# A change to a kernel

A Trainium2 kernel in raw Bass. Each change is traced through the code before it is run; then its result is given, and at the end why.

## The inputs

The reference program's inputs, by name, type and shape:

~~~text
L0_attn_x: float32 [4, 512, 128]
L0_attn_W_dq: float32 [64, 128]
L0_attn_W_uq: float32 [128, 64]
L0_attn_W_dkv: float32 [64, 128]
L0_attn_W_uk: float32 [128, 64]
L0_attn_W_uv: float32 [128, 64]
L0_attn_W_o: float32 [128, 128]
L0_ffn_router_w: float32 [128, 8]
L0_ffn_w0_kernel: float32 [8, 128, 688]
L0_ffn_w1_kernel: float32 [8, 128, 688]
L0_ffn_wo_kernel: float32 [8, 688, 128]
L1_attn_Wq: float32 [128, 128]
L1_attn_Wk: float32 [128, 128]
L1_attn_Wv: float32 [128, 128]
L1_attn_Wo: float32 [128, 128]
L1_attn_bo: float32 [128]
L1_ffn_Wr1: float32 [128, 32]
L1_ffn_br1: float32 [32]
L1_ffn_Wr2: float32 [32, 8]
L1_ffn_br2: float32 [8]
L1_ffn_Ws1: float32 [128, 512]
L1_ffn_bs1: float32 [512]
L1_ffn_Ws2: float32 [512, 128]
L1_ffn_bs2: float32 [128]
L1_ffn_We1: float32 [8, 128, 512]
L1_ffn_be1: float32 [8, 512]
L1_ffn_We2: float32 [8, 512, 128]
L1_ffn_be2: float32 [8, 128]
~~~

## The kernel

This version passes the check below. Parts that the changes do not touch are left out, as marked.

~~~python
from contextlib import ExitStack
import concourse.bass as bass
from concourse import mybir
F32 = mybir.dt.float32
F32R = mybir.dt.float32r
BF16 = mybir.dt.bfloat16
ALU = mybir.AluOpType
ACT = mybir.ActivationFunctionType
AX = mybir.AxisListType.X
P = 128
BATCH, SEQ, C = 4, 512, 128
TOK = BATCH * SEQ
TILES = TOK // P
# ... lines 14 to 16 left out
G, E = 8, 8
GTOK = TOK // G
CAP = (int(2.0 * GTOK / E) + 3) // 4 * 4
HID0 = 688
HCH = -(-HID0 // P)
HP = 8 * -(-HID0 // (8 * HCH))
HSZ = [min(HP, HID0 - HP * c) for c in range(HCH)]
# ... lines 24 to 31 stand in the diff
E1 = E + 1
RH = C // 4
# ... lines 34 to 89 left out
    def step(self, ins):
        self.need(self.mark(ins))
# ... lines 92 to 103 left out
def program(nc, a, const, out):
    ctx = ExitStack()
    with ctx:
        where = {}
        def sb(name, shape, dt=F32):
            where[name] = -(-nc.sbuf_base // 32) * 32
            return ctx.enter_context(nc.sbuf_tensor(name, shape, dt))
        def over(name, under, skip, shape, dt):
            return nc.alloc_sbuf_tensor_at(name, shape, dt, offset=where[under] + skip)
        def sem(name):
            return ctx.enter_context(nc.semaphore(name))
        def sems(phase, names):
            return {n: sem(f"{phase}_{n}") for n in names.split()}
        K = sb("consts", [P, CONST_N])
        def const_part(name, rows=P):
            lo, hi = CONST_AT[name]
            return K[0:rows, lo:hi]
        IDENT, IOTA = const_part("ident"), const_part("iota")
# ... lines 122 to 127 stand in the diff
        mask_qk_b = sb("mask_qk_b", [P, P], BF16)
        mask_kq_b = sb("mask_kq_b", [P, P], BF16)
        ones = sb("ones", [1, P])
        X = sb("X", [P, TILES, C])
        normed = sb("normed", [P, 2 * TOK])
        XN = normed[:, 0:TOK].rearrange("p (t c) -> p t c", t=TILES)
        XT = normed[:, TOK:2 * TOK]
# ... lines 135 to 144 left out
        lg, ex, raw, eq, key, m1, rest, m2, tmp8 = [te("r_" + n) for n in
                                                   "lg ex raw eq key m1 rest m2 tmp8".split()]
        m1_b, m1c_b, m2_b = te("r_m1b", BF16), te("r_m1cb", BF16), te("r_m2b", BF16)
        top, sm, rs, km, gate1, gate2, slot1, slot2 = [tt("t_" + n) for n in
                                                                   "top sm rs km gate1 gate2 slot1 slot2".split()]
        w1t, w2t, e2t, dent = [tt("t_" + n) for n in "w1 w2 e2 den".split()]
        rw = sb("rw", [P, E])
        warena = sb("warena", [P, max(2 * (2 * HID0 + HCH * C), E1 * HID1)])
        aarena = sb("aarena", [P, max(10 * SEQ, E1 * HID1)], F32R)
        at = [(2 * HID0 + HCH * C) * n for n in range(2)]
# ... lines 155 to 170 stand in the diff
        br1c = sb("br1c", [RH, 1])
        wr2 = sb("wr2", [RH + 1, E])
# ... lines 173 to 175 left out
        d1 = sb("d1", [P, E1, ICH, C])
        u1l = over("u1_low", "u1", 0, [P, E1, HID1], F32R)
# ... lines 178 to 196 left out
        awk, at = {}, 0
        for n, rows, cols in (("dq", KVL, C), ("uq", C, KVL), ("dkv", KVL, C), ("uk", C, KVL), ("uv", C, KVL),
                              ("o", C, C), ("q1", C, C), ("k1", C, C), ("v1", C, C), ("o1", C, C),
                              ("uqT", KVL, C), ("woT0", C, C), ("mqT", C, C), ("keffT", KVL, C), ("veff", KVL, C), ("be1_rows", E1 * ICH, P), ("be2_rows", E1, C)):
# ... lines 201 to 212 left out
        qk_hi = aarena[:, 8 * SEQ:10 * SEQ].rearrange("p (k q) -> p k q", k=2)
        mx = sb("mx", [P, 2, QT, 4])
        nm = sb("nm", [4, 2, SEQ], F32R)
        vtok = XN
        va = [eo_f[:, 512 * n:512 * n + 512].rearrange("p (t r v) -> p t r v", t=QT, r=4) for n in range(4)]
        pt = wide_part(0, QT * 4 * SEQ).rearrange("p (s r q) -> p s r q", s=QT, r=4)
        osb = eo_f[:, 4 * 512:5 * 512]
# ... lines 220 to 226 stand in the diff
        sc_t = eo_f[:, 1536:1536 + 4 * NH * NH].rearrange("p (s q k) -> p s q k", s=4, q=NH)
        pr_t = eo_f[:, 2560:2560 + 4 * NH * NH].rearrange("p (s q k) -> p s q k", s=4, q=NH)
        hmax, hsum, hrec = [sb(n, [P, 4, NH]) for n in ("hmax", "hsum", "hrec")]
        pvs = sb("pvs", [P, 2, NH, HD])
        heads_d = nc.dram_tensor("heads_d", (BATCH, NH, SEQ, HD), F32).ap()
        orec = sb("orec", [P, 16])
        otmp = sb("otmp", [P, 16, HD])
        prepared = [(uqT, KVL, C), (woT0, C, C), (wq_rep[:, :, 0:3, :], C, C), (mqT, C, C), (keffT, KVL, C), (veff, KVL, C),
                    (wk_rep[:, :, 0:3, :], C, C), (wv[:, :], C, C)] + \
                   [(wqkv[:, C * n:C * n + C], C, C) for n in range(3)] + \
                   [(woT1[:, :], C, C), (be1c[:, :, :].rearrange("p e c -> p (e c)"), P, E1 * ICH), (be2c[:, :], P, E1)]
        repeated = (2, 6)
        pairs = [ctx.enter_context(nc.psum_tensor(f"banks{n}", [P, 2, 512], F32)) for n in range(4)]
        B = [pairs[n // 2][:, n % 2, :] for n in range(8)]
        x_in, ident_in, const_in, aw_in, f0_in, f1_in, consts_up, zeros_up, x_out = [
            sem(n) for n in "x_in ident_in const_in aw_in f0_in f1_in consts_up zeros_up x_out".split()]
        vec_self, act_self, pool_self = sem("vec_self"), sem("act_self"), sem("pool_self")
# ... lines 244 to 252 stand in the diff
        MX = "qkv_ps qkv prod max sub ex pv_free pv o o_out rows ot_ps ot out_ps x"
        PH = [sems("f0a", F0), sems("at0", AT), sems("f0b", F0),
              sems("f1a", F1), sems("at1", MX), sems("f1b", F1)]
        for half, s in enumerate(PH):
# ... lines 257 to 274 left out
        def nm_dmas(eng, s, units):
            for u, j in units:
                eng.wait_ge(s["nm"], u + 1)
# ... lines 278 to 281 left out
        def _(sp):
            sp.dma_start(IDENT, const[:, 0:P]).then_inc(ident_in, 16)
            xv = a["L0_attn_x"].rearrange("b (t p) c -> p (b t) c", p=P)
            for q in range(4):
                sp.dma_start(X[:, 4 * q:4 * q + 4, :], xv[:, 4 * q:4 * q + 4, :]).then_inc(x_in, 16)
            sel_at, _ = CONST_AT["sel"]
            sp.dma_start(K[:, P:sel_at], const[:, P:sel_at]).then_inc(const_in, 16)
            sp.dma_start(K[0:VW, sel_at:], const[0:VW, sel_at:]).then_inc(const_in, 16)
            sp.dma_start(rw[:, :], a["L0_ffn_router_w"]).then_inc(f0_in, 16)
            for n, name in (("dq", "L0_attn_W_dq"), ("uq", "L0_attn_W_uq"), ("dkv", "L0_attn_W_dkv"),
                            ("uk", "L0_attn_W_uk"), ("uv", "L0_attn_W_uv"), ("o", "L0_attn_W_o"),
                            ("q1", "L1_attn_Wq"), ("k1", "L1_attn_Wk"), ("v1", "L1_attn_Wv"), ("o1", "L1_attn_Wo")):
                sp.dma_start(awk[n], a[name]).then_inc(aw_in, 16)
            sp.dma_start(bo_r[:, :], a["L1_attn_bo"].rearrange("(o c) -> o c", o=1)).then_inc(aw_in, 16)
            f1 = "L1_ffn_"
            sp.dma_start(be1_rows[0:E * ICH, :], a[f1 + "be1"].rearrange("e (c p) -> (e c) p", p=P)).then_inc(aw_in, 16)
            sp.dma_start(be1_rows[E * ICH:E1 * ICH, :], a[f1 + "bs1"].rearrange("(c p) -> c p", p=P)).then_inc(aw_in, 16)
            sp.dma_start(be2_rows[0:E, :], a[f1 + "be2"]).then_inc(aw_in, 16)
            sp.dma_start(be2_rows[E:E + 1, :], a[f1 + "bs2"].rearrange("(o c) -> o c", o=1)).then_inc(aw_in, 16)
            sp.dma_start(wr1[:, :], a[f1 + "Wr1"]).then_inc(f1_in, 16)
# ... lines 302 to 324 stand in the diff
                    nm_dmas(sp, s, [(4 * i + 2 + n, (2 + n) % 4) for n in range(4)])
                nm_dmas(sp, s, [(14, 2), (15, 3)])
            def mixing(s):
                with sp.Fori(0, BATCH) as i:
                    for n in range(4):
                        sp.wait_ge(s["o"], 4 * i + n + 1)
# ... lines 331 to 333 left out
                    sp.wait_ge(s["o_out"], 64 * i + 64)
                    rows = heads_d[bass.ds(i, 1), :, :, :].rearrange("b h s d -> (b h s d)")
                    sp.dma_start(o_rows[:, bass.ds(4 * i, 4), :], rows.rearrange("(t p c) -> p t c", p=P, c=C))\
                      .then_inc(s["rows"], 16)
            experts(PH[0])
            sp.dma_start(u1[:, 0:E, :], a[f1 + "We1"].rearrange("e c i -> c e i")).then_inc(f1_in, 16)
            sp.dma_start(u1[:, E, :], a[f1 + "Ws1"]).then_inc(f1_in, 16)
            maxima(PH[1])
            sp.wait_ge(PH[0]["down"], E)
            experts(PH[2])
            sp.wait_ge(PH[2]["up"], HCH * E)
            for e in range(E):
                sp.dma_start(d1[:, e, :, :], a[f1 + "We2"][e].rearrange("(c p) o -> p c o", p=P)).then_inc(d1_in, 16)
            sp.dma_start(d1[:, E, :, :], a[f1 + "Ws2"].rearrange("(c p) o -> p c o", p=P)).then_inc(d1_in, 16)
            mixing(PH[4])
            for q in range(4):
                sp.wait_ge(PH[5]["x"], q + 1)
                sp.dma_start(out.rearrange("b (t p) c -> p (b t) c", p=P)[:, 4 * q:4 * q + 4, :],
                             X[:, 4 * q:4 * q + 4, :]).then_inc(x_out, 16)
            sp.wait_ge(x_out, 64)
        @block.gpsimd
        def _(pool):
# ... lines 356 to 359 left out
            pool.memset(wk_rep[:, :, :, :], 0.0)
            pool.memset(wpad[:, :, :], 0.0).then_inc(zeros_up, 1)
# ... lines 362 to 378 stand in the diff
                                     vtok[:, bass.ds(4 * b, 4), 4 * HD * j:4 * HD * (j + 1)]
                                     .rearrange("p t (r d) -> p t r d", r=4)).then_inc(s["va"], 1)
                pool.wait_ge(s["v"], 4)
                for j in range(4):
                    ins = pool.memset(va[j][:, :, :, :], 0.0)
                ch.step(ins)
                for j in range(4):
                    pool.memset(va[j][:, :, :, HD:HD + 1], 1.0)
                for j in range(4):
                    fill(0, j)
                with pool.Fori(0, 3) as i:
                    for j in range(4):
                        pool.wait_ge(s["pv"], 4 * i + j + 1)
                        fill(i + 1, j)
            def mixing(s):
                def products(u, j):
# ... lines 395 to 397 left out
                    pool.tensor_tensor(*head_products(u, j, NH - POOL_HEADS, NH), ALU.mult).then_inc(s["prod"], 1)
                def less_max(u, j):
                    pool.wait_ge(s["max"], u + 1)
                    m3 = hmax[:, j, :].unsqueeze(2).to_broadcast([P, NH, NH])
                    pool.tensor_tensor(sc_t[:, j, :, :], sc_t[:, j, :, :], m3, ALU.subtract).then_inc(s["sub"], 1)
                def weigh(u, j):
                    pool.wait_ge(s["ex"], u + 1)
# ... lines 405 to 410 left out
                def step(u, j, first=False, last=False):
                    if not last:
                        products(u + 1, (j + 1) % 4)
                    if not first:
                        weigh(u - 1, (j + 3) % 4)
                    less_max(u, j)
# ... lines 417 to 429 left out
            def split_weights():
                for n in range(SPLITS):
                    full, hi, lo = expert_weights(n)
                    pool.wait_ge(split_h, n + 1)
                    pool.tensor_tensor(lo, full, hi.bitcast(F32), ALU.subtract).then_inc(split_l, 1)
                pool.wait_ge(split_l, SPLITS)
            def mixture1(s):
                bias_row(s)
                for k in range(BLOCKS * ICH):
                    pool.wait_ge(s["silu"], k + 1)
                    pool.tensor_tensor(hid_l[:, k % RING, :], hid_f[:, k % RING, :],
                                       hid_h[:, k % RING, :].bitcast(F32), ALU.subtract).then_inc(s["rest_s"], 1)
                def add(i, e):
# ... lines 443 to 447 left out
                    pool.tensor_tensor(total if e == E - 1 else part, part, wout[:, e % 2, :], ALU.add).then_inc(s["sum"], 1)
                for e in range(1, E):
                    add(0, e)
                with pool.Fori(1, BLOCKS) as i:
# ... lines 452 to 461 stand in the diff
            mixture1(PH[5])
        @block.scalar
        def _(act):
# ... lines 465 to 470 left out
            def norm(s):
                for q in range(4):
                    act.wait_ge(ln["xt_ps"], BLOCKS * s["half"] + q + 1)
                    dst = XT if s["split"] is None else XTH
                    act.activation(dst[:, 512 * q:512 * q + 512], B[q % 2], ACT.Copy).then_inc(ln["xt"], 1)
            def high_weights(first, last):
                for n in range(first, last):
# ... lines 478 to 480 left out
                    act.activation(hi, full, ACT.Copy).then_inc(split_h, 1)
            def take(k):
                dst, rows, cols = prepared[k]
                act.wait_ge(prep_ps, k + 1)
                src = B[k % 2][0:rows, 0:cols]
                if k in repeated:
                    src = src.rearrange("p (h d) -> p h d", h=NH).unsqueeze(2).to_broadcast([P, NH, 3, HD])
                act.activation(dst, src, ACT.Copy).then_inc(prep_sb, 1)
            def mixture0(s, first):
                norm(s)
                act.wait_ge(s["shifted"], 1)
# ... lines 492 to 531 stand in the diff
                       .then_inc(s["eot"], 1)
                    if not first:
# ... lines 534 to 537 left out
            def mixture1(s):
# ... lines 539 to 543 left out
                act.wait_ge(s["shifted"], 1)
                act.activation(ex[:, :, :], lg[:, :, :], ACT.Exp).then_inc(s["ex"], 1)
                def hidden(k, ring, e, c, high):
                    act.wait_ge(s["up"], k + 1)
# ... lines 548 to 589 left out
                def step(u, j, base, do):
                    n = base
                    for x in range(8):
                        kt, rp = x // 2, x % 2
                        q0 = P * kt
                        act.wait_ge(s["st"], 8 * u + x + 1)
                        act.activation(pt[:, kt, 2 * rp:2 * rp + 2, q0:SEQ], pairs[1 + rp][:, :, q0:SEQ],
                                       ACT.Exp, scale=SCALE).then_inc(s["exp"], 1)
                        if x in (0, 4) and "a" in do:
                            hi(n, x // 4)
                            n += 1
                        if x == 1 and "o" in do:
                            act.wait_ge(s["pv"], u)
                            act.activation(osb, B[7], ACT.Copy).then_inc(s["os"], 1)
                        if x == 2 and "m" in do:
                            max_hi(n, u + 1, (j + 1) % 4)
                            n += 1
# ... lines 607 to 624 left out
            def mixing(s):
# ... lines 626 to 638 left out
                def turned(b):
# ... lines 640 to 670 left out
        def _(dve):
            ch = Chain(dve, vec_self)
            def bc(col, n=E):
                return col.unsqueeze(2).to_broadcast([P, TILES, n])
            def bce(row):
                return row.unsqueeze(1).to_broadcast([P, TILES, E])
            def tables():
# ... lines 678 to 683 stand in the diff
                dve.tensor_copy(mask_kq_b[:, :], const_part("mask_kq")).then_inc(consts_up, 1)
            parts = 0
            def norm_stats(t0, t1):
                nonlocal parts
# ... lines 688 to 694 left out
                dve.tensor_scalar(std[:, t0:t1], mv[:, t0:t1, 1], EPS, None, ALU.add).then_inc(ln["var"], 1)
# ... lines 696 to 707 left out
            def softmax(s, bank):
                dve.wait_ge(s["logits"], 1)
                lps = bank[:, 0:TILES * E].rearrange("p (t e) -> p t e", e=E)
                ch.step(dve.tensor_reduce(top[:, :], lps, AX, ALU.max))
                dve.tensor_tensor(lg[:, :, :], lps, bc(top[:, :]), ALU.subtract).then_inc(s["shifted"], 1)
                dve.wait_ge(s["ex"], 1)
# ... lines 714 to 724 left out
            def slots(ps, one_hot, slot):
                ch.step(dve.tensor_tensor(tmp8[:, :, :], ps, bce(SLOT0), ALU.add))
                ch.step(dve.tensor_tensor(tmp8[:, :, :], tmp8[:, :, :], one_hot[:, :, :], ALU.mult))
                return dve.tensor_reduce(slot[:, :], tmp8[:, :, :], AX, ALU.add)
            def mixture0(s, first):
                if first:
                    norm_stats(0, TILES)
                    norm_apply(0, TILES, parts)
                    tables()
                dve.sem_inc(s["hid"], 2)
                softmax(s, B[2])
                first_max(raw, gate1, m1)
# ... lines 737 to 793 stand in the diff
                        norm_apply(4 * q - 4, 4 * q, parts)
                    norm_stats(4 * q, 4 * q + 4)
                norm_apply(TILES - 4, TILES, parts)
# ... lines 797 to 802 left out
            def mixture1(s):
# ... lines 804 to 808 left out
                dve.tensor_tensor(e2t[:, :], gate2[:, :], gate1[:, :], ALU.subtract).then_inc(s["dlt"], 1)
# ... lines 810 to 832 left out
                def high(i, e):
                    k = (ICH * e + ICH - 1) % RING
                    dve.wait_ge(s["silu"], BLOCKS * ICH + E * ICH * i + ICH * (e + 1))
                    dve.tensor_copy(hid_h[:, k, :], hid_f[:, k, :]).then_inc(s["hi"], 1)
# ... lines 837 to 852 left out
                def block(i, first=False, last=False):
                    for e in range(E):
                        nxt = (i, e + 1) if e + 1 < E else (i + 1, 0)
                        more = e + 1 < E or not last
# ... lines 857 to 884 left out
            def attention(s):
# ... lines 886 to 897 left out
                def maxima(u, j, g):
                    r, blocks = MAXIMA[g]
                    dve.wait_ge(s["mx_ps"], NMAX * u + g + 1)
                    at = 0
# ... lines 902 to 919 left out
                def step(u, b, j, base, do):
                    n = base
                    for x in range(8):
                        if "b" in do:
                            maxima(u + 2, (j + 2) % 4, MAX_FIRST[x])
                        if x == 7 and "o" in do:
                            heads_add(n - 1, u - 1, b if j else b - 1, (j + 3) % 4)
                        if x in (1, 5) and "a" in do:
                            split(n, u + 3, (j + 3) % 4, x // 4)
                            n += 1
                        if x == 3 and "m" in do:
                            max_lo(n, u + 1, (j + 1) % 4)
                            n += 1
                        if x == 6 and "o" in do:
                            heads_out(n, u - 1)
                            n += 1
                        if "b" in do and x in MAX_SECOND:
                            maxima(u + 2, (j + 2) % 4, MAX_SECOND[x])
# ... lines 938 to 965 left out
            def mixing(s):
                def outputs(u, j):
                    dve.wait_ge(s["pv"], u + 1)
                    p4 = pvp[:, j % 2, :].rearrange("p (q d k) -> p q d k", q=NH, d=HD)
                    dve.tensor_reduce(pvs[:, j % 2, :, :], p4, AX, ALU.add).then_inc(s["pv_free"], 1)
# ... lines 971 to 975 left out
                def step(u, j, score=True, total=True, out=True):
                    summed = ch.n
                    if score:
                        dve.wait_ge(s["qkv"], u + 1)
                        made = ch.mark(dve.tensor_tensor(*head_products(u, j, 0, NH - POOL_HEADS), ALU.mult))
                    if out:
                        ch.need(summed)
                        inverse = ch.mark(dve.reciprocal(hrec[:, (j + 2) % 4, :], hsum[:, (j + 2) % 4, :]))
                        outputs(u - 2, (j + 2) % 4)
                    if score:
                        ch.need(made)
                        dve.wait_ge(s["prod"], u + 1)
                        p4 = prod[:, j % 2, :].rearrange("p (q k d) -> p q k d", q=NH, k=NH)
                        reduced = ch.mark(dve.tensor_reduce(sc_t[:, j, :, :], p4, AX, ALU.add))
                    if out:
                        ch.need(inverse)
                        divide(u - 2, (j + 2) % 4)
                    if score:
                        ch.need(reduced)
                        dve.tensor_reduce(hmax[:, j, :], sc_t[:, j, :, :], AX, ALU.max).then_inc(s["max"], 1)
                    if total:
                        dve.wait_ge(s["ex"], u)
                        ch.mark(dve.tensor_reduce(hsum[:, (j + 3) % 4, :], pr_t[:, (j + 3) % 4, :, :], AX, ALU.add))
# ... lines 999 to 1037 left out
        def _(pe):
# ... lines 1039 to 1049 left out
            def give(k):
                need, lhsT, rhs = gives[k]
                _, rows, cols = prepared[k]
# ... lines 1053 to 1072 left out
            def parts(out, wh, wl, xh, xl, start=True, stop=True):
                pe.matmul(out, wh, xh, start=start, stop=False)
                pe.matmul(out, wh, xl, start=False, stop=False)
                return pe.matmul(out, wl, xh, start=False, stop=stop)
            def mixture0(s, first):
# ... lines 1078 to 1082 left out
                    pe.wait_ge(ln["xt"], BLOCKS * s["half"] + t // 4 + 1)
                    ins = pe.matmul(B[2][:, E * t:E * t + E], xt_tile(t), rw[:, :], start=True, stop=True)
# ... lines 1085 to 1096 stand in the diff
                for k in range(2):
# ... lines 1098 to 1150 stand in the diff
                    for ep in range(EP):
                        ins = pe.transpose(B[g % 2][:, P * ep:P * ep + P], eo[:, g, 2 * ep:2 * ep + 2, :].rearrange("p e c -> p (e c)"), IDENT)
                    ins.then_inc(s["eot_ps"], 1)
                slots_turn(0)
                for g in range(G):
                    if g + 1 < G:
                        slots_turn(g + 1)
                    pe.wait_ge(s["eot"], g + 1)
# ... lines 1159 to 1166 left out
            def mixture1(s):
                norm(s)
                pe.wait_ge(split_l, EARLY + 1)
                for q in range(BLOCKS):
# ... lines 1171 to 1175 left out
                    parts(B[4 + q % 2][0:RH, :], wr1_h[:, :], wr1_l[:, :], XTH[:, cols], XTL[:, cols]).then_inc(s["h1_ps"], 1)
# ... lines 1177 to 1181 left out
                def up(k, block, e, c):
# ... lines 1183 to 1187 left out
                def down(bank, ring, e, c):
                    return parts(bank, d1h[:, e, c, :], d1l[:, e, c, :], hid_h[:, ring, :], hid_l[:, ring, :],
                                 start=(c == 0), stop=(c == ICH - 1))
# ... lines 1191 to 1248 left out
            def attention(s):
# ... lines 1250 to 1269 left out
                def rows(u, j, g):
# ... lines 1271 to 1274 left out
                    at = P * blocks[0]
# ... lines 1276 to 1278 left out
                    at = 0
# ... lines 1280 to 1411 left out
~~~

## The check

Each version is built for the chip and then run in the instruction-level simulator with its race detector on. The run must end, and the outputs must be finite and agree with the reference within bounds. A version can fail by a data race, a semaphore race, a deadlock, NaN or inf, wrong values, a read of memory that it has not written, or a refusal by the build. The simulator fills memory that was never written with NaN and refuses most reads of bytes that still belong to an earlier tile.

## Change 1, to the kernel above

~~~diff
--- before.py
+++ after.py
@@ -24,8 +24,9 @@
 SLOTS = E * CAP
 SPLITS0 = HCH // 2
 SPLIT_AT = {HCH - SPLITS0 + k: slice(2 * HP * k, min(2 * HP * (k + 1), HID0)) for k in range(SPLITS0)}
-TURN = [2, 4]
 OUT0 = [2, 3, 4, 7]
+DOWN0 = [4, 7]
+RING0 = 4
 EP = SLOTS // P
 HID1 = 512
 ICH = HID1 // P
@@ -122,6 +123,7 @@
         REV, SLOT0 = const_part("rev"), const_part("slot0")
         Q_LO, K_LO, K_ONE = const_part("q_lo"), const_part("k_lo"), const_part("k_one")
         ident_b = sb("ident_b", [P, P], BF16)
+        ident_r = sb("ident_r", [P, P], F32R)
         upper_b = sb("upper_b", [P, P], BF16)
         ones_b = sb("ones_b", [P, P], BF16)
         sel_b = sb("sel_b", [VW, E * P], BF16)
@@ -155,16 +157,19 @@
         w_f = [warena[:, o:o + 2 * HID0].rearrange("p (k h) -> p k h", k=2) for o in at]
         wo_s = [warena[:, o + 2 * HID0:o + 2 * HID0 + HCH * C].rearrange("p (c m) -> p c m", c=HCH) for o in at]
         wide = sb("wide", [P, TILES, SLOTS])
-        dsp = over("dsp", "aarena", 0, [P, 4, SLOTS], F32)
-        cmb = over("cmb", "aarena", 4 * 4 * SLOTS, [P, 4, SLOTS], F32)
-        cmb_tmp = over("cmb_tmp", "aarena", 4 * 8 * SLOTS, [P, 2, SLOTS], F32)
+        dsp = over("dsp", "aarena", 0, [P, 4, SLOTS], F32R)
+        gate_t = over("gate_parts", "aarena", 4 * 4 * SLOTS, [P, TILES, 2, E], F32R)
+        wo_h = over("wo_high", "aarena", 4 * (4 * SLOTS + 2 * TILES * E), [P, 2, HCH, C], F32R)
+        gate_s = sb("gate_s", [P, G, EP])
         ei = sb("ei", [P, E, G, CAP])
         eo = sb("eo", [P, G, E, CAP])
         ei_h = over("ei_high", "ei", 0, [P, E, G, CAP], F32R)
         w_h = sb("w_high", [P, 2, HID0], F32R)
         w_l = [over(f"w_low{n}", "warena", 4 * o, [P, 2, HID0], F32R) for n, o in enumerate(at)]
-        gel = normed[:, 0:2 * 512].rearrange("p (k s) -> p k s", k=2)
-        hid = normed[:, 2 * 512:(2 + HCH) * 512].rearrange("p (c s) -> p c s", c=HCH)
+        wo_l = [over(f"wo_low{n}", "warena", 4 * (o + 2 * HID0), [P, HCH, C], F32R) for n, o in enumerate(at)]
+        hid0_f = normed[:, 0:RING0 * 512].rearrange("p (c s) -> p c s", c=RING0)
+        hid0_l = over("hid0_low", "normed", 0, [P, RING0, 512], F32R)
+        hid0_h = over("hid0_high", "normed", 4 * RING0 * 512, [P, RING0, 512], F32R)
         wr1 = sb("wr1", [P, RH])
         wr1_h = sb("wr1_h", [P, RH], F32R)
         wr1_l = sb("wr1_l", [P, RH], F32R)
@@ -220,7 +225,7 @@
         prod = wide_part(0, 2 * NH * NH * HD).rearrange("p (s x) -> p s x", s=2)
         pvp = wide_part(4, 2 * NH * HD * NH).rearrange("p (s x) -> p s x", s=2)
         o_all = ei_f[:, 0:TOK].rearrange("p (t c) -> p t c", t=TILES)
-        o_T = sb("o_T", [P, 4 * P])
+        o_T = over("o_T", "nm", 0, [P, 4 * P], F32)
         o_rows = ei_f[:, TOK:2 * TOK].rearrange("p (t c) -> p t c", t=TILES)
         qk_t = eo_f[:, 0:4 * 2 * C].rearrange("p (s c) -> p s c", s=4)
         vT_t = eo_f[:, 1024:1024 + 4 * C].rearrange("p (s d h) -> p s d h", s=4, d=HD)
@@ -244,9 +249,8 @@
         prep_ps, prep_sb = sem("prep_ps"), sem("prep_sb")
         ln = sems("ln", "var std xn xt_ps xt xl")
         split_h, split_l, d1_in = sem("split_h"), sem("split_l"), sem("d1_in")
-        mx0 = sems("mx0", "w_in0 w_in1 wh wl el")
-        F0 = ("logits shifted ex m1 p1 m1c p2 gates disp disp_ps ei up gelu hid down eo cmb "
-              "eot_ps eot ct_ps ct out x")
+        mx0 = sems("mx0", "w_in0 w_in1 wo_in0 wo_in1 wh wl oh ol m1 p1 m1c p2 gates gt gs_ps gs ei el turned hh rest")
+        F0 = ("logits shifted ex disp disp_ps up gelu hid down eo eot_ps eot ct_ps ct out x")
         F1 = ("ones_row h1_ps h1 logits shifted ex dlt e2 wpad wt_ps wt wb_ps wb up silu hi rest_s rest down shared "
               "wout sum out x")
         AT = ("v_ps v va a_full a_hi a_free mx_ps mx nm_hi nm nm_dma st exp pv os heads")
@@ -302,23 +306,25 @@
             sp.dma_start(br1c[:, :], a[f1 + "br1"].rearrange("(p o) -> p o", o=1)).then_inc(f1_in, 16)
             sp.dma_start(wr2[0:RH, :], a[f1 + "Wr2"]).then_inc(f1_in, 16)
             sp.dma_start(wr2[RH:RH + 1, :], a[f1 + "br2"].rearrange("(o e) -> o e", o=1)).then_inc(f1_in, 16)
-            def load_expert(n, e):
-                e = bass.ds(e, 1)
-                sp.dma_start(w_f[n][:, 0, :], a["L0_ffn_w0_kernel"][e, :, :].rearrange("e m h -> m (e h)"))\
-                  .then_inc(mx0[f"w_in{n}"], 16)
-                sp.dma_start(w_f[n][:, 1, :], a["L0_ffn_w1_kernel"][e, :, :].rearrange("e m h -> m (e h)"))\
-                  .then_inc(mx0[f"w_in{n}"], 16)
-                wo = a["L0_ffn_wo_kernel"][e, :, :].rearrange("e h m -> (e h) m")
+            def load_up(n, e):
+                for k, w in enumerate(("w0", "w1")):
+                    sp.dma_start(w_f[n][:, k, :], a[f"L0_ffn_{w}_kernel"][bass.ds(e, 1), :, :].rearrange("e m h -> m (e h)"))\
+                      .then_inc(mx0[f"w_in{n}"], 16)
+            def load_out(n, e):
+                wo = a["L0_ffn_wo_kernel"][bass.ds(e, 1), :, :].rearrange("e h m -> (e h) m")
                 sp.dma_start(wo_s[n][0:HP, 0:HCH - 1, :], wo[0:HP * (HCH - 1), :].rearrange("(c p) m -> p c m", p=HP))\
-                  .then_inc(mx0[f"w_in{n}"], 16)
-                sp.dma_start(wo_s[n][0:HSZ[-1], HCH - 1, :], wo[HP * (HCH - 1):HID0, :]).then_inc(mx0[f"w_in{n}"], 16)
+                  .then_inc(mx0[f"wo_in{n}"], 16)
+                sp.dma_start(wo_s[n][0:HSZ[-1], HCH - 1, :], wo[HP * (HCH - 1):HID0, :]).then_inc(mx0[f"wo_in{n}"], 16)
             def experts(s):
                 for n in range(2):
-                    load_expert(n, n)
+                    load_up(n, n)
+                    load_out(n, n)
                 with sp.Fori(0, E // 2 - 1) as i:
                     for n in range(2):
+                        sp.wait_ge(s["up"], HCH * (2 * i + n + 1))
+                        load_up(n, 2 * i + n + 2)
                         sp.wait_ge(s["down"], 2 * i + n + 1)
-                        load_expert(n, 2 * i + n + 2)
+                        load_out(n, 2 * i + n + 2)
             def maxima(s):
                 nm_dmas(sp, s, [(0, 0), (1, 1)])
                 with sp.Fori(0, 3) as i:
@@ -362,17 +368,27 @@
             def first_low(s):
                 pool.wait_ge(mx0["wh"], SPLITS0 * (E * s["pass"] + 1))
                 pool.tensor_tensor(w_l[0][:, :, :], w_f[0], w_h[:, :, :].bitcast(F32), ALU.subtract).then_inc(mx0["wl"], SPLITS0)
-            def combine_rows(s):
-                pool.wait_ge(s["gates"], 1)
-                for t in range(TILES):
-                    if t >= 4:
-                        pool.wait_ge(s["ct_ps"], t - 3)
-                    for n, (sl, gate) in enumerate(((slot1, gate1), (slot2, gate2))):
-                        ins = pool.tensor_scalar(cmb_tmp[:, n, :], IOTA, sl[:, t:t + 1], gate[:, t:t + 1],
-                                                 ALU.is_equal, ALU.mult)
-                    ch.step(ins)
-                    pool.tensor_tensor(cmb[:, t % 4, :], cmb_tmp[:, 0, :], cmb_tmp[:, 1, :], ALU.add).then_inc(s["cmb"], 1)
-                    pool.wait_ge(s["cmb"], t + 1)
+            def low_parts(s):
+                def pair(i, last=False):
+                    for n in range(2):
+                        e = E * s["pass"] + 2 * i + n
+                        for k, (rows, c) in enumerate(((HP, slice(0, HCH - 1)), (HSZ[-1], slice(HCH - 1, HCH)))):
+                            pool.wait_ge(mx0["oh"], 2 * e + k + 1)
+                            pool.tensor_tensor(wo_l[n][0:rows, c, :], wo_s[n][0:rows, c, :], wo_h[0:rows, n, c, :].bitcast(F32),
+                                               ALU.subtract).then_inc(mx0["ol"], 1)
+                        tiles = wide[:, bass.ds(4 * i + 2 * n, 2), :].rearrange("p t (e s) -> p t e s", e=EP)
+                        g4 = gate_s[:, bass.ds(2 * i + n, 1), :].unsqueeze(3).to_broadcast([P, 2, EP, P])
+                        pool.tensor_tensor(tiles, tiles, g4, ALU.mult).then_inc(s["ct"], 1)
+                        if not (last and n == 1):
+                            for k, hc in enumerate(SPLIT_AT.values()):
+                                pool.wait_ge(mx0["wh"], SPLITS0 * (e + 1) + k + 1)
+                                pool.tensor_tensor(w_l[1 - n][:, :, hc], w_f[1 - n][:, :, hc], w_h[:, :, hc].bitcast(F32),
+                                                   ALU.subtract).then_inc(mx0["wl"], 1)
+                pool.wait_ge(mx0["gs"], s["pass"] + 1)
+                pool.wait_ge(mx0["turned"], TILES * (s["pass"] + 1))
+                with pool.Fori(0, E // 2 - 1) as i:
+                    pair(i)
+                pair(E // 2 - 1, last=True)
             def values(s):
                 def fill(b, j):
                     pool.tensor_copy(va[j][:, :, :, 0:HD],
@@ -452,10 +468,10 @@
                     for e in range(1, E):
                         add(i, e)
             first_low(PH[0])
-            combine_rows(PH[0])
+            low_parts(PH[0])
             values(PH[1])
             first_low(PH[2])
-            combine_rows(PH[2])
+            low_parts(PH[2])
             split_weights()
             mixture1(PH[3])
             mixing(PH[4])
@@ -492,40 +508,55 @@
                 act.activation(ex[:, :, :], lg[:, :, :], ACT.Exp).then_inc(s["ex"], 1)
                 if first:
                     act.wait_ge(zeros_up, 1)
-                act.wait_ge(mx0["w_in0"], 64 + 32 * E * s["pass"])
+                act.wait_ge(mx0["w_in0"], 32 + 16 * E * s["pass"])
                 act.activation(w_h[:, :, :], w_f[0], ACT.Copy).then_inc(mx0["wh"], SPLITS0)
                 for g in range(G):
                     act.wait_ge(s["disp_ps"], g + 1)
                     act.activation(ei_h[:, :, g, :], B[5 + g % 2].rearrange("p (e c) -> p e c", e=E), ACT.Copy)\
-                       .then_inc(s["ei"], 1)
+                       .then_inc(mx0["ei"], 1)
+                    for t in (2 * g, 2 * g + 1):
+                        act.wait_ge(s["ct_ps"], t + 1)
+                        act.activation(wide[:, t, :], B[2 + t % 2], ACT.Copy).then_inc(mx0["turned"], 1)
                     if first:
                         for k in range(2 * g, min(2 * g + 2, len(prepared))):
                             take(k)
-                act.sem_inc(s["eo"], 1)
+                act.sem_inc(s["eo"], 2)
                 if not first:
                     act.wait_ge(f1_in, 16 * F1_LOADS)
                     high_weights(0, EARLY)
-                def pair(i, last=False):
+                def outputs(i, n):
+                    act.wait_ge(s["down"], 2 * i + n + 1)
+                    act.activation(eo[:, :, bass.ds(2 * i + n, 1), :].rearrange("p g e c -> p g (e c)"),
+                                   B[DOWN0[n]].rearrange("p (g c) -> p g c", g=G), ACT.Copy).then_inc(s["eo"], 1)
+                def high(c, i, n, first, last):
+                    if c < 2:
+                        rows, cc = ((HP, slice(0, HCH - 1)), (HSZ[-1], slice(HCH - 1, HCH)))[c]
+                        if c == 0:
+                            act.wait_ge(mx0[f"wo_in{n}"], 32 * (i + 1) + 16 * E * s["pass"])
+                        act.activation(wo_h[0:rows, n, cc, :], wo_s[n][0:rows, cc, :], ACT.Copy).then_inc(mx0["oh"], 1)
+                    elif c == 2 and not (first and n == 0):
+                        outputs(i if n else i - 1, 1 - n)
+                    elif c in SPLIT_AT and not (last and n == 1):
+                        if c == min(SPLIT_AT):
+                            act.wait_ge(mx0[f"w_in{1 - n}"], 32 * (i + n + 1) + 16 * E * s["pass"])
+                        hc = SPLIT_AT[c]
+                        act.activation(w_h[:, :, hc], w_f[1 - n][:, :, hc], ACT.Copy).then_inc(mx0["wh"], 1)
+                def pair(i, first=False, last=False):
                     for n in range(2):
-                        more = not (last and n == 1)
                         for c in range(HCH):
                             m = HSZ[c]
                             k = 2 * HCH * i + HCH * n + c
+                            ring = (HCH * n + c) % RING0
                             act.wait_ge(s["up"], k + 1)
-                            act.wait_ge(s["hid"], k + 1)
-                            act.activation(gel[0:m, c % 2, :], B[c % 2][0:m, :], ACT.Gelu_apprx_tanh)\
-                               .then_inc(s["gelu"], 1)
-                            if more and c in SPLIT_AT:
-                                if c == min(SPLIT_AT):
-                                    act.wait_ge(mx0[f"w_in{1 - n}"], 64 * (i + n) + 64 + 32 * E * s["pass"])
-                                hc = SPLIT_AT[c]
-                                act.activation(w_h[:, :, hc], w_f[1 - n][:, :, hc], ACT.Copy).then_inc(mx0["wh"], 1)
-                        act.wait_ge(s["down"], 2 * i + n + 1)
-                        act.activation(eo[:, :, bass.ds(2 * i + n, 1), :].rearrange("p g e c -> p g (e c)"),
-                                       B[4].rearrange("p (g c) -> p g c", g=G), ACT.Copy).then_inc(s["eo"], 1)
-                with act.Fori(0, E // 2 - 1) as i:
+                            act.activation(hid0_f[0:m, ring, :], B[c % 2][0:m, :], ACT.Gelu_apprx_tanh).then_inc(s["gelu"], 1)
+                            high(c, i, n, first, last)
+                            act.wait_ge(s["hid"], k + 3)
+                            act.activation(hid0_h[0:m, ring, :], hid0_f[0:m, ring, :], ACT.Copy).then_inc(mx0["hh"], 1)
+                pair(0, first=True)
+                with act.Fori(1, E // 2 - 1) as i:
                     pair(i)
                 pair(E // 2 - 1, last=True)
+                outputs(E // 2 - 1, 1)
                 for g in range(G):
                     act.wait_ge(s["eot_ps"], g + 1)
                     act.activation(ei[:, g, :, :].rearrange("p a b -> p (a b)"), B[g % 2], ACT.Copy)\
@@ -678,6 +709,7 @@
                 dve.wait_ge(ident_in, 16)
                 dve.wait_ge(const_in, 32)
                 dve.tensor_copy(ident_b[:, :], IDENT)
+                dve.tensor_copy(ident_r[:, :], IDENT)
                 dve.tensor_copy(upper_b[:, :], const_part("upper"))
                 dve.tensor_copy(sel_b[:, :], const_part("sel", VW))
                 dve.tensor_copy(mask_qk_b[:, :], const_part("mask_qk"))
@@ -737,57 +769,64 @@
                 ch.step(dve.scalar_tensor_tensor(rest[:, :, :], m1[:, :, :], 0.5, raw[:, :, :], ALU.is_lt, ALU.mult))
                 first_max(rest, gate2, m2)
                 dve.tensor_copy(m1_b[:, :, :], m1[:, :, :])
-                dve.tensor_copy(m2_b[:, :, :], m2[:, :, :]).then_inc(s["m1"], 1)
-                dve.wait_ge(s["p1"], 1)
+                dve.tensor_copy(m2_b[:, :, :], m2[:, :, :]).then_inc(mx0["m1"], 1)
+                dve.wait_ge(mx0["p1"], s["pass"] + 1)
                 places = B[3][:, 0:TILES * E].rearrange("p (t e) -> p t e", e=E)
                 kept(places, m1)
-                dve.tensor_copy(m1c_b[:, :, :], m1[:, :, :]).then_inc(s["m1c"], 1)
+                dve.tensor_copy(m1c_b[:, :, :], m1[:, :, :]).then_inc(mx0["m1c"], 1)
                 ch.step(slots(places, m1, slot1))
-                dve.wait_ge(s["p2"], 1)
+                dve.wait_ge(mx0["p2"], s["pass"] + 1)
                 places = B[4][:, 0:TILES * E].rearrange("p (t e) -> p t e", e=E)
                 kept(places, m2)
-                slots(places, m2, slot2).then_inc(s["gates"], 1)
-                dve.wait_ge(s["gates"], 1)
+                slots(places, m2, slot2).then_inc(mx0["gates"], 1)
+                dve.wait_ge(mx0["gates"], s["pass"] + 1)
+                def gate_parts():
+                    ch.step(dve.tensor_tensor(m1[:, :, :], m1[:, :, :], bc(gate1[:, :]), ALU.mult))
+                    ch.step(dve.tensor_tensor(m2[:, :, :], m2[:, :, :], bc(gate2[:, :]), ALU.mult))
+                    ch.step(dve.tensor_tensor(rest[:, :, :], m1[:, :, :], m2[:, :, :], ALU.add))
+                    ch.step(dve.tensor_copy(gate_t[:, :, 0, :], rest[:, :, :]))
+                    dve.tensor_tensor(gate_t[:, :, 1, :], rest[:, :, :], gate_t[:, :, 0, :].bitcast(F32), ALU.subtract)\
+                        .then_inc(mx0["gt"], 1)
                 def low_inputs(g):
-                    dve.wait_ge(s["ei"], g + 1)
+                    dve.wait_ge(mx0["ei"], G * s["pass"] + g + 1)
                     dve.tensor_tensor(ei_l[:, :, g, :], B[5 + g % 2].rearrange("p (e c) -> p e c", e=E),
                                       ei_h[:, :, g, :].bitcast(F32), ALU.subtract).then_inc(mx0["el"], 1)
                 for t in range(TILES):
                     d = t % 4
                     if t >= 4:
-                        dve.wait_ge(s["disp_ps"], t // 2 - 1)
+                        dve.wait_ge(s["ct_ps"], t - 3)
                     dve.tensor_scalar(dsp[:, d, :], IOTA, slot1[:, t:t + 1], None, ALU.is_equal).then_inc(s["disp"], 1)
                     dve.wait_ge(s["disp"], 2 * t + 1)
-                    dve.scalar_tensor_tensor(dsp[:, d, :], IOTA, slot2[:, t:t + 1], dsp[:, d, :], ALU.is_equal, ALU.add)\
+                    dve.scalar_tensor_tensor(dsp[:, d, :], IOTA, slot2[:, t:t + 1], dsp[:, d, :].bitcast(F32), ALU.is_equal, ALU.add)\
                        .then_inc(s["disp"], 1)
+                    if t == 1:
+                        gate_parts()
                     if t % 2 and t > 1:
                         low_inputs(t // 2 - 1)
                 low_inputs(G - 1)
-                def low_weights(i, n, c):
-                    hc = SPLIT_AT[c]
-                    dve.wait_ge(mx0["wh"], SPLITS0 * (E * s["pass"] + 2 * i + n + 1) + c - min(SPLIT_AT) + 1)
-                    dve.tensor_tensor(w_l[1 - n][:, :, hc], w_f[1 - n][:, :, hc], w_h[:, :, hc].bitcast(F32),
-                                      ALU.subtract).then_inc(mx0["wl"], 1)
-                def pair(i, last=False):
+                dve.wait_ge(mx0["gs_ps"], s["pass"] + 1)
+                parts_ps = B[4].rearrange("p (g x) -> p g x", g=G)
+                halves = [(slice(CAP * k, CAP * k + CAP), k) for k in range(P // CAP)]
+                stride = 2 * E + P // CAP
+                for h, k in halves:
+                    ins = dve.tensor_copy(gate_s[h, :, :], parts_ps[h, :, k:k + stride * (EP - 1) + 1:stride])
+                ch.step(ins)
+                for h, k in halves:
+                    ins = dve.tensor_tensor(gate_s[h, :, :], gate_s[h, :, :],
+                                            parts_ps[h, :, E + k:E + k + stride * (EP - 1) + 1:stride], ALU.add)
+                ins.then_inc(mx0["gs"], 1)
+                with dve.Fori(0, E // 2) as i:
                     for n in range(2):
-                        more = not (last and n == 1)
                         for c in range(HCH):
                             m = HSZ[c]
-                            dve.wait_ge(s["gelu"], 2 * HCH * i + HCH * n + c + 1)
-                            dve.tensor_tensor(hid[0:m, c, :], gel[0:m, c % 2, :], B[2 + c % 2][0:m, :], ALU.mult)\
+                            k = 2 * HCH * i + HCH * n + c
+                            ring = (HCH * n + c) % RING0
+                            dve.wait_ge(s["gelu"], k + 1)
+                            dve.tensor_tensor(hid0_f[0:m, ring, :], hid0_f[0:m, ring, :], B[2 + c % 2][0:m, :], ALU.mult)\
                                .then_inc(s["hid"], 1)
-                            if more and c - 1 in SPLIT_AT:
-                                low_weights(i, n, c - 1)
-                            if c in TURN:
-                                k = TURN.index(c)
-                                dve.wait_ge(s["ct_ps"], 4 * i + 2 * n + k + 1)
-                                dve.tensor_copy(wide[:, bass.ds(4 * i + 2 * n + k, 1), :].rearrange("p t s -> p (t s)"),
-                                                B[5 + k]).then_inc(s["ct"], 1)
-                        if more:
-                            low_weights(i, n, HCH - 1)
-                with dve.Fori(0, E // 2 - 1) as i:
-                    pair(i)
-                pair(E // 2 - 1, last=True)
+                            dve.wait_ge(mx0["hh"], E * HCH * s["pass"] + k + 1)
+                            dve.tensor_tensor(hid0_l[0:m, ring, :], hid0_f[0:m, ring, :], hid0_h[0:m, ring, :].bitcast(F32),
+                                              ALU.subtract).then_inc(mx0["rest"], 1)
                 for q in range(BLOCKS):
                     add_half(s, q, B[OUT0[q]])
                     if q > 0:
@@ -1085,12 +1124,12 @@
                 ins.then_inc(s["logits"], 1)
                 def par(m, k):
                     return m.rearrange("p (g k) e -> p g k e", k=2)[:, :, k, :]
-                pe.wait_ge(s["m1"], 1)
+                pe.wait_ge(mx0["m1"], s["pass"] + 1)
                 ps = B[3][:, 0:TILES * E].rearrange("p (t e) -> p t e", e=E)
                 pe.matmul(ps, upper_b[:, :], m1_b[:, :, :], start=True, stop=False, skip_group_check=True)
                 pe.matmul(par(ps, 1), ones_b[:, :], par(m1_b[:, :, :], 0), start=False, stop=True,
-                          skip_group_check=True).then_inc(s["p1"], 1)
-                pe.wait_ge(s["m1c"], 1)
+                          skip_group_check=True).then_inc(mx0["p1"], 1)
+                pe.wait_ge(mx0["m1c"], s["pass"] + 1)
                 ps = B[4][:, 0:TILES * E].rearrange("p (t e) -> p t e", e=E)
                 pe.matmul(ps, upper_b[:, :], m2_b[:, :, :], start=True, stop=False, skip_group_check=True)
                 pe.matmul(par(ps, 1), ones_b[:, :], par(m2_b[:, :, :], 0), start=False, stop=False, skip_group_check=True)
@@ -1098,53 +1137,73 @@
                     for j in range(2):
                         ins = pe.matmul(par(ps, k), ones_b[:, :], par(m1c_b[:, :, :], j), start=False,
                                         stop=(k == 1 and j == 1), skip_group_check=True)
-                ins.then_inc(s["p2"], 1)
+                ins.then_inc(mx0["p2"], 1)
                 for g in range(G):
                     if g >= 2:
                         pe.wait_ge(mx0["el"], G * s["pass"] + g - 1)
                     for k in range(2):
                         t = 2 * g + k
                         pe.wait_ge(s["disp"], 2 * t + 2)
-                        ins = pe.matmul(B[5 + g % 2], XN[:, t, :], dsp[:, t % 4, :], start=(k == 0), stop=(k == 1))
+                        ins = pe.matmul(B[5 + g % 2], XN[:, t, :], dsp[:, t % 4, :].bitcast(F32), start=(k == 0), stop=(k == 1))
                     ins.then_inc(s["disp_ps"], 1)
+                    if g == 0:
+                        pe.wait_ge(mx0["gt"], s["pass"] + 1)
+                    for ep in range(EP):
+                        for k in range(2):
+                            t = 2 * g + k
+                            at = 2 * E * (EP * g + ep)
+                            ins = pe.matmul(B[4][:, at:at + 2 * E], dsp[:, t % 4, P * ep:P * ep + P],
+                                            gate_t[:, t, :, :].rearrange("p k e -> p (k e)"), start=(k == 0), stop=(k == 1))
+                    if g == G - 1:
+                        ins.then_inc(mx0["gs_ps"], 1)
+                    for t in (2 * g, 2 * g + 1):
+                        if t >= 2:
+                            pe.wait_ge(mx0["turned"], TILES * s["pass"] + t - 1)
+                        for ep in range(EP):
+                            ins = pe.matmul(B[2 + t % 2][:, P * ep:P * ep + P], dsp[:, t % 4, P * ep:P * ep + P], ident_r[:, :],
+                                            start=True, stop=True)
+                        ins.then_inc(s["ct_ps"], 1)
                     if first:
                         if g == 0:
                             pe.wait_ge(aw_in, 16 * 15)
                         for k in range(2 * g, min(2 * g + 2, len(gives))):
                             give(k)
                 pe.wait_ge(mx0["el"], G * (s["pass"] + 1))
-                with pe.Fori(0, E // 2) as i:
+                def down(i, n, c):
+                    if c == 0:
+                        pe.wait_ge(s["eo"], 2 * i + n + 1)
+                    if c in (0, HCH - 1):
+                        pe.wait_ge(mx0["ol"], 2 * (E * s["pass"] + 2 * i + n) + 1 + (c > 0))
+                    pe.wait_ge(mx0["rest"], HCH * (E * s["pass"] + 2 * i + n) + c + 1)
+                    m = HSZ[c]
+                    ring = (HCH * n + c) % RING0
+                    ins = parts(B[DOWN0[n]], wo_h[0:m, n, c, :], wo_l[n][0:m, c, :], hid0_h[0:m, ring, :], hid0_l[0:m, ring, :],
+                                start=(c == 0), stop=(c == HCH - 1))
+                    if c == HCH - 1:
+                        ins.then_inc(s["down"], 1)
+                def pair(i, first=False):
                     for n in range(2):
-                        pe.wait_ge(mx0[f"w_in{n}"], 64 * i + 64 + 32 * E * s["pass"])
                         xin = [v[:, bass.ds(2 * i + n, 1), :, :].rearrange("p e g c -> p (e g c)") for v in (ei_h, ei_l)]
-                        def down(c):
-                            if c == 0:
-                                pe.wait_ge(s["eo"], 2 * i + n + 1)
-                            pe.wait_ge(s["hid"], 2 * HCH * i + HCH * n + c + 3)
-                            ins = pe.matmul(B[4], wo_s[n][0:HSZ[c], c, :], hid[0:HSZ[c], c, :],
-                                            start=(c == 0), stop=(c == HCH - 1))
-                            if c == HCH - 1:
-                                ins.then_inc(s["down"], 1)
                         for c in range(HCH):
                             m = HSZ[c]
                             hc = slice(HP * c, HP * c + m)
                             pe.wait_ge(s["hid"], 2 * HCH * i + HCH * n + c + 1)
-                            pe.wait_ge(mx0["wl"], SPLITS0 * (E * s["pass"] + 2 * i + n) + c // 2 + 1)
+                            if c % 2 == 0:
+                                pe.wait_ge(mx0["wl"], SPLITS0 * (E * s["pass"] + 2 * i + n) + c // 2 + 1)
                             for k in range(2):
                                 ins = parts(B[2 * k + c % 2][0:m, :], w_h[:, k, hc], w_l[n][:, k, hc], *xin)
                             ins.then_inc(s["up"], 1)
                             if c >= 2:
-                                down(c - 2)
-                            if c in TURN:
-                                k = TURN.index(c)
-                                pe.wait_ge(s["cmb"], 4 * i + 2 * n + k + 1)
-                                for ep in range(EP):
-                                    ins = pe.transpose(B[5 + k][:, P * ep:P * ep + P], cmb[:, 2 * n + k, P * ep:P * ep + P], IDENT)
-                                ins.then_inc(s["ct_ps"], 1)
-                        down(HCH - 2)
-                        down(HCH - 1)
-                pe.wait_ge(s["eo"], E + 1)
-                pe.wait_ge(s["ct"], TILES)
+                                down(i, n, c - 2)
+                            elif not (first and n == 0):
+                                down(i if n else i - 1, 1 - n, HCH + c - 2)
+                pair(0, first=True)
+                with pe.Fori(1, E // 2) as i:
+                    pair(i)
+                for c in (HCH - 2, HCH - 1):
+                    down(E // 2 - 1, 1, c)
+                pe.wait_ge(s["eo"], E + 2)
+                pe.wait_ge(s["ct"], G)
                 def slots_turn(g):
                     if g >= 2:
                         pe.wait_ge(s["eot"], g - 1)
~~~

### Trace

1. Hunks in order.
 - Constants: TURN goes; DOWN0=[4,7] and RING0=4 come.
 - `ident_r` is added (512 B).
 - `dsp` becomes F32R. `gate_t` and `wo_h` lie over `aarena`; `gate_s` is new; `wo_l` lies over `warena`; `hid0_f/l/h` lie over `normed`.
 - `o_T` moves over `nm`.
 - Semaphores move from F0 to mx0, and mx0 grows to 21 names.
 - SP: `load_up` and `load_out` replace `load_expert`.
 - Pool: `low_parts` replaces `combine_rows`.
 - ACT: turned copies in dispatch from B2/B3 into `wide`; `high`; `outputs`.
 - DVE: `ident_r`, `gate_parts`, the `gate_s` reads of B4, and the ring products.
 - PE: gate matmuls into B4, turns into B2/B3, and split down products into B4/B7.

2. Sizes. GTOK=256, CAP=64, SLOTS=512, EP=4, HCH=6, HP=120, HSZ=[120]*5+[88], SPLITS0=3, SPLIT_AT={3:0-240, 4:240-480, 5:480-688}. `aarena` holds 5120 words; dsp takes 2048, gate_t 256 and wo_h 1536, ending at 3840. `normed` holds 4096 words: hid0_f/l take 0-2047 and hid0_h takes 2048-4095. `nm` reserves 4096 B per partition and `o_T` needs 2048. SBUF shrinks overall: +512, +128, -2048. Semaphores change by -14 and +16, and the printed names total about 156, below the 256 on the core, of which some are reserved. Closed.

3. Gate layout. The matmul for (g, ep) writes columns 64g+16ep to +15 of B4, the last ending at 512. Slot 128ep+p belongs to expert 2ep+p//64, so its high part sits at 16ep+2ep+k = 18ep+k. The code has `stride = 2 * E + P // CAP` = 18 and reads k, k+18, k+36, k+54; the low part is 8 further, ending at 63 for k=1. The start flag clears bits in the bank at each ep, but each k=1 matmul directly follows its own k=0, and cleared bits keep data by the Trainium skill's PSUM page. `gate_s` is complete before `gs`. Correct.

4. Does the dispatch pipeline deadlock? DVE at t=4 waits ct_ps>=1. PE at g=0 needs gt, which `gate_parts` gives at t==1. PE at g=2 waits el>=1, given at t=3 by low_inputs(0), which needs ei(0) from ACT. At t=8 DVE waits ct_ps>=5, which is g=2's first turn; that needs turned>=3, done by ACT at g=1. The last, t=15, waits ct_ps>=12, from g=5. The `ct_ps` of tile t-4 follows all its dispatch and gate reads, so reuse of dsp is safe. No cycle.

5. Expert loads. w_in0 receives 32 per expert, 128 per pass; ACT waits 32 for expert 0, then 32*(i+n+1) for the other buffer. For e=1, n=0, i=0: w_in1>=32. For e=2: w_in0>=64. For e=7, n=0, i=3: w_in1>=128. `load_up(n, e+2)` waits up>=6(e+1). `load_out` waits down>=e+1, which PE reaches at chunk 1 of expert e+1 and ACT needs only at chunk 0 of expert e+2. Closed.

6. Ring. Twelve chunks per pair and RING0=4 give ring=k%4. ACT's gelu(k) waits up k+1. PE issues up(k-2), down(k-4), up(k-1), down(k-3), up(k), and the Trainium skill's TensorE page says MATMULs complete in program order, so down(k-4) has read the slot. `hid` begins at 2, so `hid >= k+3` means product k is done. DVE then waits hh k+1 before writing hid0_l. Closed.

7. Down banks. `eo` starts at 2; down(e,0) waits eo>=e+1, so output e-2 has left that bank. The final value is 10 = E+2. Does down(0,0) overwrite B4 before `gate_s` has read it? It waits `ol` >= 1, and Pool gives `ol` only after `pool.wait_ge(mx0["gs"], ...)`. Ordered. `wide` is scaled only after turned>=16, and PE waits ct>=8. Closed.

8. w_h reuse: at c=3 ACT overwrites columns 0-239 after up(3); at c=4 240-479 after up(4); at c=5 the rest after up(5). Closed.

9. B2 and B3 between dispatch and experts. ACT reads them with `act.activation(wide[:, t, :], B[2 + t % 2], ACT.Copy).then_inc(mx0["turned"], 1)`. The next PE writer after t=15 is pair(0): `parts(B[2 * k + c % 2][0:m, :], ...)`, which for k=1 writes B2 at c=0 and B3 at c=1. Which wait makes PE stay behind the copies of t=14 and t=15?
 - The turn of t=15 waited `turned` >= 14 only, meaning tiles 0 to 13.
 - `pe.wait_ge(mx0["el"], 8)`: DVE's low_inputs(7) waits ei>=8. ACT increments ei at g=7 before its waits and copies for t=14 and t=15. DVE itself waits only ct_ps, up to 12.
 - `hid` >= 1 and >= 2: met by `dve.sem_inc(s["hid"], 2)` before routing.
 - `wl` >= 1: met by `first_low`, which adds 3 before `low_parts` waits on turned.
 - Gives at g=7: `prepared` has 14 entries, so range(14,14) is empty, and gives 12 and 13 belong to g=6.
 
 Nothing remains. The lines from the ct_ps increment to pair(0) are all printed, with no other wait. c=2 does wait hid>=3, which follows gelu(0) and so ACT's copies, but B2 and B3 have been written by then.

10. Could timing or another chain order it? Gelu(0) is behind the copies on ACT, but it consumes up(0) and cannot hold up(0) back. Three matmuls into B0, and those into B2 before B3, give only delay. In pass 1 the same gap holds, with turned>=30, el>=16 and wl>=25 from `first_low(PH[2])`. The PSUM page requires a semaphore guard by bank × quadrant.

11. Remaining points. `wide` is now written during dispatch, while the gives still read `awk`; the placement of `awk` is left out, so nothing is concluded. The Pool scaling of `wide` has matching shapes [P,2,4,128], SBUF only.

12. Ranking. Counts, layout and liveness hold, so no hang or wrong index is expected. The missing order between ACT's last reads of B2/B3 (t=14, 15) and PE's first expert writes there is present on every schedule, and is met at the end of the first dispatch. Delays may keep the values right, but the race detector should report two unordered accesses to a PSUM bank. The forecast is a data race.

Verdict before the run: it fails with a data race (chance of passing: 14 in 100).

### Result

The version failed with a data race.

~~~text
PsumBankConflict: PSUM bank conflict (core 0): PE WRITE(banks1) and the earlier Activation READ(banks1) both use PSUM bank 2, partitions 0-31, and nothing orders them: the earlier instruction is Activation instruction #44 and engine PE is only synchronized with Activation instructions through #43.
Prior Instruction I-1118 : ACT Activation wait:S[f0a_ct_ps]>=15 out=[dt.float32@wide_set+7168:[[8192, 128], [1, 512]]] in=[dt.float32@banks1_set:[[1024, 128], [1, 512]], 0, 1, 0] func=ActivationFunctionType.Copy  update:S[mx0_turned]++1
Current Instruction I-6488 :  PE Matmult out=[dt.float32@banks1_set:[[1024, 120], [1, 512]]] in=[dt.float32r@ei_high_54_set:[[4096, 128], [1, 512]], dt.float32r@w_high_set+688:[[1376, 128], [1, 120]]] start_tensor_calc=True stop_tensor_calc=False tile_size=(128, 128) tile_position=(0, 0) 
~~~

## Trying a fix

Step 9 found this fault. Activation instruction #44, waiting `ct_ps` >= 15, is its copy of tile 14 from B2; PE is synchronized only through #43. The PE write is pair(0)'s first product into B2. PE needs all 16 `turned` counts of the pass first; a wait after the dispatch loop also covers B3 and pass 1.

~~~diff
--- before.py
+++ after.py
@@ -1170,4 +1170,5 @@
                             give(k)
                 pe.wait_ge(mx0["el"], G * (s["pass"] + 1))
+                pe.wait_ge(mx0["turned"], TILES * (s["pass"] + 1))
                 def down(i, n, c):
                     if c == 0:
~~~

The wait for 16, then 32, puts both last copies before any expert product. It cannot deadlock: ACT's copies need only `ct_ps`, which PE has already issued, and nothing from pair(0). No semaphore or byte is added. The ring, the down banks and the weight buffers recount as ordered. What remains is a fault first reached in the experts or later, where arenas are shared by left-out lines, or a value error there. Chance of passing: 80 in 100.

The patched version passed the check.

The run confirms that the added wait removes the reported conflict and that the kernel ends with correct values; it was not run on a chip. It cures the fault. The first write into B2 needs only 15 counts, so PE gives up overlapping its first B0 and B2 products with the tile 15 copy. The forecast says "ACT's copies need only `ct_ps`", but ACT first passes waits for `w_in0`, `disp_ps` and, in the first pass, `zeros_up` and `prep_ps`. SP and Pool meet `w_in0` and `zeros_up` without pair(0), and PE gives `disp_ps` in the dispatch loop. The lines of `give` that should raise `prep_ps` are partly left out; it is called only in that loop, before the added wait.

## Why change 1 failed

The rule that decides the case is the Trainium skill's, on its PSUM page: accesses by two engines to one PSUM bank and quadrant must be ordered by a semaphore, whatever the addresses. A count that the same engine gave before its last copies does not cover them.

The old kernel turned through `B[5 + k]` inside the expert loop, so no ACT turn read B2 or B3 there.

A chip is exposed too. The same page says that a TensorE write and a ScalarE access on one bank and quadrant at once raise `PSUM_COLLISION` with wrong data. Whether the two would overlap in time there is not run.

The trace in hindsight. The forecast of a data race was right, and step 9 decided it.

One wording in step 9 is false: "DVE itself waits only ct_ps, up to 12". In that stretch DVE also waits for `disp`, for `ei` up to 8 and, after `low_inputs(G - 1)`, for `gs_ps`. None of them follows the copies of tiles 14 and 15, so the finding holds.

Step 9 also takes the length of `gives`, whose list is left out, from `prepared` (14 entries). The message shows the B2 gap in the first pass. The gaps at B3 and in the second pass follow from the same lines but were not reported, and the patched version's pass does not show them one by one.

To carry over. When PSUM turns move to banks that a later matmul loop writes first, check that some order, such as a wait on PE before its first write to each bank, covers the last copies out of that bank, not just an earlier increment by the same engine.
